# A change to a kernel

A Trainium2 kernel in raw Bass. Each change is traced through the code before it is run; then its result is given, and at the end why.

## The inputs

The reference program's inputs, by name, type and shape:

~~~text
L0_attn_x: float32 [16, 256, 128]
L0_attn_w_attn: float32 [128, 384]
L0_attn_b_attn: float32 [384]
L0_attn_w_proj: float32 [128, 128]
L0_attn_b_proj: float32 [128]
L0_ffn_router_w: float32 [128, 8]
L0_ffn_router_b: float32 [8]
L0_ffn_w1: float32 [8, 128, 1024]
L0_ffn_b1: float32 [8, 1024]
L0_ffn_w2: float32 [8, 512, 128]
L0_ffn_b2: float32 [8, 128]
L1_attn_Wq: float32 [128, 128]
L1_attn_Wk: float32 [128, 128]
L1_attn_Wv: float32 [128, 128]
L1_attn_Wo: float32 [128, 128]
L1_attn_gn_weight: float32 [128]
L1_attn_gn_bias: float32 [128]
L1_ffn_wqkv: float32 [2, 128, 1536]
L1_ffn_q_scale: float32 [2, 64]
L1_ffn_k_scale: float32 [2, 64]
L1_ffn_wo: float32 [2, 512, 128]
L1_ffn_ln_g: float32 [2, 128]
L1_ffn_ln_b: float32 [2, 128]
L1_ffn_w1: float32 [2, 128, 682]
L1_ffn_b1: float32 [2, 682]
L1_ffn_w2: float32 [2, 341, 128]
L1_ffn_b2: float32 [2, 128]
~~~

## The kernel

This version passes the check below. Parts that the changes do not touch are left out, as marked.

~~~python
import numpy as np
from contextlib import ExitStack
from dataclasses import dataclass
from typing import Callable
import concourse.bass as bass
from concourse import mybir
F32 = mybir.dt.float32
BF16 = mybir.dt.bfloat16
ACT = mybir.ActivationFunctionType
ALU = mybir.AluOpType
AX = mybir.AxisListType
P = 128
B, T = 16, 256
# ... lines 14 to 19 left out
EPS = 1e-5
# ... lines 21 to 35 left out
class Stage:
    sync: Callable
    tensor: Callable
    scalar: Callable
    vector: Callable
    gpsimd: Callable
    there: Callable
    free: Callable
def nothing(eng):
    pass
def in_one_block(nc, stages):
    with nc.Block() as block:
        @block.sync
        def _(sp):
            for st in stages:
                st.sync(sp)
        @block.tensor
        def _(pe):
            for st in stages:
                st.tensor(pe)
        @block.scalar
        def _(act):
            for st in stages:
                st.scalar(act)
        @block.vector
        def _(dve):
            for st in stages:
                st.vector(dve)
        @block.gpsimd
        def _(pool):
            for st in stages:
                st.gpsimd(pool)
def runs(u, total):
    return not isinstance(u, int) or 0 <= u < total
def is_first(u):
    return isinstance(u, int) and u == 0
def at_least(u, n):
    return not isinstance(u, int) or u >= n
def local_attention(nc, g, sem, room, layer, prev, turn=0, load_table=True, tail=None, head=None):
    U = B * CH
    S0, B0, H0 = turn * U, turn * B, turn * 16 * B
    wq, wo, tab = g.l1_wqkv[layer], g.l1_wo[layer], g.l1_tab[layer]
    qk_ps, qkT_ps, pt_ps, z_ps = g.bank[0], g.bank[1], g.bank[5], g.bank[7][:, 0:T]
    v_ps, ol = g.bank[2][:, 0:T], (g.bank[2][:, T:2 * T], g.bank[6][:, 0:T])
    s_ps, s_pair, ls = (g.bank[3], g.bank[4]), g.bank_pair3[:, :, 0:T], g.bank_pair3[:, :, T:T + 2]
    sq, t1, t2, t3, ss, lnn, rn, qk, v, hT = (room[x] for x in ("sq", "t1", "t2", "t3", "ss", "lnn", "rn", "qk", "v", "hT"))
    nm, rl, pr, pt, o0, oT = (room[x] for x in ("nm", "rl", "pr", "pt", "o0", "oT"))
    h_zero, proj_ready, sq_ready = sem("h_zero"), sem("proj_ready"), sem("sq_ready")
    h_there = [sem(f"h_there{k}") for k in range(2)]
    rotated, summed, ss_ready, ln_ready, rn_ready = sem("rotated"), sem("summed"), sem("ss_ready"), sem("ln_ready"), sem("rn_ready")
    scaled, turned, qk_ready, s_ready, nm_ready = sem("scaled"), sem("turned"), sem("qk_ready"), sem("s_ready"), sem("nm_ready")
    p_ready, rl_ready, normed, ptp_ready, pt_ready = sem("p_ready"), sem("rl_ready"), sem("normed"), sem("ptp_ready"), sem("pt_ready")
    vp_ready, v_ready, ol_ready, o0_ready, o_ready = sem("vp_ready"), sem("v_ready"), sem("ol_ready"), sem("o0_ready"), sem("o_ready")
    wo_ready, z_ready, masked = sem("wo_ready"), sem("z_ready"), sem("masked")
    mm = nc.tensor.matmul
    def tokens(x, b):
        return x[:, ds(b * T, T)] if not isinstance(b, int) else x[:, b * T:(b + 1) * T]
    def steps(i):
        for k in range(2):
            for j in range(CH):
                yield CH * (2 * i + k) + j, 2 * i + k, k, j
    def begins(s, only):
        return runs(s, U) and (s == only if only is not None else not (is_first(s) and head is not None))
    def others(engine, eng, s):
        if tail is not None and isinstance(s, int):
            for step, k in tail.get((engine, s), ()):
                if engine == "gpsimd":
                    eng.wait_ge(normed, S0 + min(s - 2, U))
                    eng.wait_ge(scaled, S0 + min(s, U))
                    eng.wait_ge(summed, S0 + min(s + 1, U))
                step(eng, k)
    def sync(sp):
        for b in range(B):
            z, h = tokens(g.z, b), hT[:, b % 2, :]
            if b % 2 == 0:
                prev.there(sp, b // 2)
            if b >= 2:
                sp.wait_ge(vp_ready, S0 + CH * (b - 1))
            sp.dma_start(h[0:64, :], z[0:64, :]).then_inc(h_there[b % 2], 16)
            sp.dma_start(h[64:P, 1:T], z[64:P, 0:T - 1]).then_inc(h_there[b % 2], 16)
    def tensor_body(pe, i, only=None):
        for s, b, k, j in steps(i):
            if not isinstance(s, int):
                for n in (1, 3, 4):
                    pe.compute_val(S0 + s - n)
            if begins(s, only):
                pe.wait_ge(h_there[k], H0 + 32 * (i + 1))
                if is_first(s):
                    if layer == 0:
                        pe.wait_ge(h_zero, turn // 2 + 1)
                    prev.free(pe, 0)
                    pe.wait_ge(g.late_loaded, 16)
                if at_least(s, 1):
                    pe.wait_ge(rotated, S0 + s)
                for t in range(2):
                    ins = mm(qk_ps[:, t * T:(t + 1) * T].rearrange("p (n c) -> p n c", n=2), hT[:, k, t * P:(t + 1) * P], wq[:, 0:2, j, :],
                             start=(t == 0), stop=(t == 1), skip_group_check=True)
                ins.then_inc(proj_ready, 1)
            if only is not None:
                continue
            u = s - 2
            if runs(u, U):
                pe.wait_ge(g.late_loaded, 16)
                pe.wait_ge(qk_ready, S0 + u + 1)
                pe.wait_ge(masked, S0 + u + 1)
                for w, q0, spans in ((0, 0, ((0, 0, WIN),)), (1, LD, ((0, 0, P),)), (0, P, ((P, P, WIN), (P + WIN, WIN, WIN))), (1, P + LD, ((P, P, P),))):
                    for col, k0, n in spans:
                        for h in range(2):
                            r = slice(h * LD, (h + 1) * LD)
                            ins = mm(s_ps[h][w * WIN:(w + 1) * WIN, col:col + n], qk[r, j % 2, q0:q0 + WIN], qk[r, j % 2, T + k0:T + k0 + n],
                                     start=False, stop=True, skip_group_check=True)
                ins.then_inc(s_ready, 1)
            u = s - 4
            if runs(u, U):
                pe.wait_ge(g.late_loaded, 16)
                pe.wait_ge(pt_ready, S0 + u + 1)
                pe.wait_ge(v_ready, S0 + (s if not isinstance(s, int) else min(s, U)))
                if at_least(u, 1):
                    pe.wait_ge(o_ready, S0 + u)
                if is_first(u):
                    prev.free(pe, 6)
                for spans in (((0, P, 0), (0, P + WIN, 0)), ((P, P, 1), (P + WIN, WIN, 1))):
                    for r, (q0, n, tile) in enumerate(spans):
                        rows = slice(r * WIN, (r + 1) * WIN)
                        for h in range(2):
                            ins = mm(ol[r][h * LD:(h + 1) * LD, q0:q0 + n], v[rows, j, tile, h * LD:(h + 1) * LD], pt[rows, j % 2, h, q0:q0 + n],
                                     start=(q0 == 0), stop=True, skip_group_check=True)
                ins.then_inc(ol_ready, 1)
            u = s - 5
            if runs(u, U):
                c = (j - 5) % CH
                pe.wait_ge(o_ready, S0 + u + 1)
                if is_first(u):
                    prev.free(pe, 7)
# ... lines 170 to 186 stand in the diff
                if at_least(s, 1):
                    pe.wait_ge(v_ready, S0 + s)
                if at_least(s, 4):
                    pe.wait_ge(o0_ready, S0 + s - 3)
                for t in range(2):
                    ins = mm(v_ps[:, t * P:(t + 1) * P], hT[:, k, t * P:(t + 1) * P], wq[:, 2, j, :], start=(t == 0), stop=(t == 1), skip_group_check=True)
                ins.then_inc(vp_ready, 1)
            u = s - 1
            if runs(u, U):
                pe.wait_ge(scaled, S0 + u + 1)
                if is_first(u):
                    prev.free(pe, 1)
                if at_least(u, 1):
                    pe.wait_ge(qk_ready, S0 + u)
                for n in range(2):
# ... lines 202 to 207 stand in the diff
    def gpsimd(pool):
        def body(i):
            for s, b, k, j in steps(i):
                u = s - 3
                if runs(u, U):
                    pool.wait_ge(rl_ready, S0 + u + 1)
                    x = pr[:, (j - 3) % 2, :, :].rearrange("p h (t n) -> p (h t) n", t=2)
                    pool.tensor_tensor(x, x, rl[:, (j - 3) % 2, :, :].rearrange("p h t -> p (h t)").unsqueeze(2).to_broadcast([P, 4, P]), ALU.mult).then_inc(normed, 1)
                u = s - 1
                if runs(u, U):
                    pool.wait_ge(rn_ready, S0 + u + 1)
                    pool.wait_ge(summed, S0 + u + 1)
                    x = t3[:, (j - 1) % 2, :].rearrange("p (m d) -> p m d", m=8)
                    pool.tensor_tensor(x, x, rn[:, (j - 1) % 2, :].unsqueeze(2).to_broadcast([P, 8, LD]), ALU.mult).then_inc(scaled, 1)
                if runs(s, U):
                    pool.wait_ge(rotated, S0 + s + 1)
                    if at_least(s, 2):
                        pool.wait_ge(turned, S0 + s - 1)
                    pool.tensor_tensor(t3[:, j % 2, :], t1[:, j % 2, :], t2[:, j % 2, :], ALU.add).then_inc(summed, 1)
                others("gpsimd", pool, s)
        if layer == 0:
            pool.memset(hT[64:P, :, 0:1], 0.0).then_inc(h_zero, 1)
            pool.wait_ge(h_zero, turn // 2 + 1)
        rounds(pool, 1, B // 2 - 1, 2, body)
        pool.wait_ge(normed, S0 + U)
    def scalar_body(act, i, only=None):
        for s, b, k, j in steps(i):
            u = s - 2
            if only is None and runs(u, U):
                act.wait_ge(turned, S0 + u + 1)
# ... lines 238 to 249 stand in the diff
                    act.wait_ge(ss_ready, S0 + s - 1)
# ... lines 251 to 264 stand in the diff
                if at_least(u, 2):
                    act.wait_ge(o_ready, S0 + u - 1)
                act.activation(o0[:, j % 2, :], ol[0], ACT.Copy).then_inc(o0_ready, 1)
            u = s - 2
            if runs(u, U):
                act.wait_ge(nm_ready, S0 + u + 1)
                if at_least(u, 2):
                    act.wait_ge(ptp_ready, S0 + u - 1)
                for h in range(2):
                    for t in range(2):
                        ins = act.activation(pr[:, j % 2, h, t * P:(t + 1) * P], s_ps[h][:, t * P:(t + 1) * P], ACT.Exp,
                                             bias=nm[:, j % 2, h, t:t + 1], accum_out=ls[:, h, t:t + 1])
                ins.then_inc(p_ready, 1)
            if runs(s, U):
                act.wait_ge(vp_ready, S0 + s + 1)
                if at_least(s, 4):
                    act.wait_ge(ol_ready, S0 + s - 3)
                act.activation(v[:, j, :, :].rearrange("p a b -> p (a b)"), v_ps, ACT.Copy).then_inc(v_ready, 1)
            others("scalar", act, s)
    def scalar(act):
        if load_table:
            act.preload_act_table_set(LN_EXP)
        rounds(act, 1, B // 2, 1, lambda i: scalar_body(act, i))
# ... lines 288 to 311 stand in the diff
                dve.tensor_tensor(z, z_ps, z, ALU.add).then_inc(z_ready, 1)
            u = s - 2
            if only is None and runs(u, U):
                dve.wait_ge(s_ready, S0 + u + 1)
                dve.tensor_reduce(nm[:, j % 2, :, :], s_pair.rearrange("p h (t n) -> p h t n", t=2), AX.X, ALU.max, negate=True).then_inc(nm_ready, 1)
            if begins(s, only):
                if is_first(s):
                    dve.wait_ge(g.tabled, 8)
                dve.wait_ge(sq_ready, S0 + s + 1)
                if at_least(s, 2):
                    dve.wait_ge(summed, S0 + s - 1)
                dve.tensor_tensor(t1[:, j % 2, :], qk_ps, tab[:, 0, :], ALU.mult)
                halves = lambda x: x.rearrange("p (m a e) -> p m a e", m=8, a=2)
# ... lines 325 to 336 stand in the diff
    if head is not None:
        head["tensor"] = lambda pe: tensor_body(pe, 0, only=0)
        head["scalar"] = lambda act: scalar_body(act, 0, only=0)
        head["vector"] = lambda dve: vector_body(dve, 0, only=0)
    def there(eng, s):
        eng.wait_ge(z_ready, B0 + 2 * s + 2)
    def free(eng, bank):
        last = (rotated, qk_ready, o_ready, rl_ready, rl_ready, pt_ready, o_ready, z_ready)
        eng.wait_ge(last[bank], B0 + B if bank == 7 else S0 + U)
    return Stage(sync=sync, tensor=tensor, scalar=scalar, vector=vector, gpsimd=gpsimd, there=there, free=free)
IN_TAIL = {("gpsimd", 64): (0,), ("gpsimd", 65): (1,), ("gpsimd", 66): (2,), ("gpsimd", 67): (3,),
           ("tensor", 64): (0,), ("tensor", 66): (1,), ("tensor", 67): (2,), ("tensor", 68): (3,),
           ("scalar", 65): (0,), ("scalar", 67): (1,), ("scalar", 68): (2,), ("scalar", 69): (3,),
           ("vector", 69): (0,), ("vector", 70): (1,)}
def constants():
    f = {}
    eye = np.eye(P, dtype=np.float32)
    f["center"] = eye - np.float32(1 / P)
    f["mean"] = np.full((P, P), 1 / P, np.float32)
    ch = np.arange(P)
    f["tiny"] = np.tile(np.array([2.0 ** 20 * 1e-24, 10 * np.log(2.0), EPS, 0], np.float32), (P, 1))
    f["ones"] = np.ones((P, P), np.float32)
    pos = np.arange(T, dtype=np.float32)
    half = np.arange(0, LD, 2, dtype=np.float32)
    inv = (1.0 / np.float32(10000.0) ** (half / np.float32(LD))).astype(np.float32)
    ang = (pos[:, None] * inv[None]).astype(np.float32).astype(np.float64)
    base = ((half + 0.4 * LD) / (1.4 * LD)).astype(np.float64)
    power = (pos - T // 2) / float(WIN // 2)
    sc = base[None] ** power[:, None].astype(np.float64)
    e = np.arange(LD) % (LD // 2)
    sign = np.where(np.arange(LD) < LD // 2, -1.0, 1.0)[None]
    c, s, x = np.cos(ang)[:, e], np.sin(ang)[:, e] * sign, sc[:, e]
    by_tile = lambda m: m.reshape(2, P, LD).transpose(1, 0, 2)
    f["l1_base"] = np.stack([np.stack([by_tile(m * x * 8.0), by_tile(m / x)], 2) for m in (c, s)], 1)
    d8 = ch % SD
    inv8 = (1.0 / np.float32(10000.0) ** (np.arange(0, SD, 2, dtype=np.float32) / np.float32(SD))).astype(np.float32)
    ang8 = (pos[:, None] * inv8[None]).astype(np.float32).astype(np.float64)
    c, s = np.cos(ang8)[:, d8 // 2].T, np.sin(ang8)[:, d8 // 2].T * np.where(d8 % 2 == 0, -1.0, 1.0)[:, None]
    r8 = SD ** -0.5
    f["l0_tab"] = np.stack([np.concatenate([c * r8, c], 1), np.concatenate([s * r8, s], 1)], 1)
    c, s = np.cos(ang8)[:, d8 % 4].T, np.sin(ang8)[:, d8 % 4].T * np.where(d8 < 4, -1.0, 1.0)[:, None]
    gam = 1.0 - 2.0 ** (-5.0 - (ch // SD)[:, None])
    up, down = gam ** pos[None].astype(np.float64) * r8, gam ** -pos[None].astype(np.float64)
    f["r1_tab"] = np.stack([np.concatenate([c * up, c * down], 1), np.concatenate([s * up, s * down], 1)], 1)
    f["head_center"] = eye - (ch[:, None] // SD == ch[None] // SD) / SD
    f["head_mean"] = (ch[:, None] // SD == ch[None] // SD) / SD
    b = {}
    b["before"] = (ch[:, None] < ch[None]).astype(np.float32)
    b["ones16"] = np.ones((P, P), np.float32)
    b["ident"] = eye
    f["ident32"] = eye
    seen = np.triu(np.ones((P, P)))
    f["tri_01"] = np.concatenate([seen, seen], 1)
    f["own8"] = (ch[:, None] % 32 // SD == np.arange(4)[None]).astype(np.float32)
    b["tri_q"] = np.concatenate([1 - seen.T, np.zeros((P, P)), 1 - seen.T], 1) * -FAR
    f["spare"] = N + 1 + np.arange(BLOCKS)[None] * P + np.arange(P)[:, None]
    f["row_of"] = np.arange(P)[:, None] * TILES
    f["tile_of"] = np.tile(1 + np.arange(TILES), (P, 1))
    f["row_in_block"] = np.tile(np.arange(P), (P, 1))
    f["below8"] = np.tile((np.arange(EX)[None] < np.arange(EX)[:, None]).reshape(1, -1), (P, 1))
    f["down8"] = np.tile(8.0 - np.arange(8), (P, 1))
    f["block_of"] = np.tile(np.arange(BLOCKS), (P, 1))
    q, n = np.arange(P)[:, None], np.arange(P)[None]
    own_first = np.where((q < WIN) & (n >= WIN), P + q - n, q - n)
    b["band_q"] = np.where((np.concatenate([q - n, own_first], 1) >= 0) & (np.concatenate([q - n, own_first], 1) <= WIN), 0, MASKED)
    f = {k: np.ascontiguousarray(v.reshape(P, -1), np.float32) for k, v in f.items()}
    b = {k: v.reshape(P, -1) for k, v in b.items()}
    return f, b
def layer_norm(nc, g, sem, room, src, dst, center, mean, shift=False, gain=None, bias=None, load=None, prev=None, load_table=True, turn=0, shifted=0, gained=0, feed=None, banks=((0, 1, 2, 3), (4, 5)), within=None, then=None):
    W = 2 * T
    U = N // W
    NB, VB = len(banks[0]), len(banks[1])
    LAG = 2
    FED = 4
    S0, SH0, G0 = turn * U, shifted * U, gained * U
    sq, lnv, rstd = (room[x] for x in ("norm_sq", "norm_lnv", "norm_rstd"))
    h_zero, h_low, h_ready, c_ready, sq_ready = sem("h_zero"), sem("h_low"), sem("h_ready"), sem("c_ready"), sem("sq_ready")
    var_ready, ln_ready, r_ready, normed_ready, done = sem("var_ready"), sem("ln_ready"), sem("r_ready"), sem("normed_ready"), sem("done")
    cb, vb = ([g.bank[k] for k in ks] for ks in banks)
    begun = dict(tensor=0, scalar=0, vector=0, gpsimd=0)
# ... lines 417 to 440 left out
    def tensor_step(pe, s):
# ... lines 442 to 457 left out
        if u >= 0:
            pe.wait_ge(sq_ready, S0 + u + 1)
            if u < VB and prev is not None:
                prev.free(pe, banks[1][u])
            if u >= VB:
                pe.wait_ge(ln_ready, S0 + u - VB + 1)
            nc.tensor.matmul(vb[u % VB], mean, sq[:, u % NB, :], start=True, stop=True).then_inc(var_ready, 1)
# ... lines 465 to 471 left out
    def scalar_step(act, s):
        u = s - LAG
        if u >= 0:
# ... lines 475 to 477 left out
            act.activation(lnv[:, u % 2, :], vb[u % VB], ACT.Ln, bias=g.tiny[:, 2:3]).then_inc(ln_ready, 1)
        if s < U:
# ... lines 480 to 482 left out
            act.activation(sq[:, s % NB, :], cb[s % NB], ACT.Square).then_inc(sq_ready, 1)
        if u >= 0:
            act.wait_ge(ln_ready, S0 + u + 1)
            if u >= NB:
                act.wait_ge(normed_ready, S0 + u - NB + 1)
            act.activation(rstd[:, u % NB, :], lnv[:, u % 2, :], ACT.Exp, scale=-0.5).then_inc(r_ready, 1)
# ... lines 489 to 495 left out
    def vector_step(dve, u):
# ... lines 497 to 500 left out
        if gain is not None:
            dve.wait_ge(normed_ready, S0 + u + 1)
            dve.tensor_scalar(part(dst, u), part(dst, u), gain, bias, ALU.mult, ALU.add).then_inc(done, 1)
# ... lines 504 to 513 left out
        for (engine, at), ks in within["when"].items():
# ... lines 515 to 518 left out
    def free(eng, bank):
        if bank in banks[0]:
            eng.wait_ge(normed_ready, S0 + U - NB + banks[0].index(bank) + 1)
        elif bank in banks[1]:
            eng.wait_ge(ln_ready, S0 + U - VB + banks[1].index(bank) + 1)
        elif feed is not None:
            feed.free(eng, bank)
        elif prev is not None:
            prev.free(eng, bank)
    return Stage(sync=sync, tensor=tensor, scalar=scalar, vector=vector, gpsimd=gpsimd, there=there, free=free)
def gated_ffn(nc, g, sem, room, layer, last, prev, turn=0, then=None):
    W = 2 * T
    U = N // W
    NC = len(HCH)
    S0 = turn * U
# ... lines 534 to 543 left out
    def tensor(pe):
        def body(i):
            for j in range(2):
                s = 2 * i + j
                if runs(s, U):
                    prev.there(pe, s)
                    for c, (c0, n) in enumerate(HCH):
                        if is_first(s):
# ... lines 552 to 573 left out
    def scalar(act):
        def body(i):
            for j in range(2):
                s = 2 * i + j
                if runs(s, U):
                    for c, (c0, n) in enumerate(HCH):
                        act.wait_ge(up_ready, NC * S0 + NC * s + c + 1)
                        act.activation(gl[0:n, c, :], bank(s, c, 1)[0:n], ACT.Gelu, bias=b1[0:n, NC + c:NC + c + 1]).then_inc(gl_ready, 1)
# ... lines 582 to 585 left out
    def vector(dve):
        def body(i):
            for j in range(2):
                s = 2 * i + j
                if runs(s, U):
                    for c, (c0, n) in enumerate(HCH):
# ... lines 592 to 594 left out
                        dve.scalar_tensor_tensor(y[0:n, j, c, :], bank(s, c, 0)[0:n], b1[0:n, c:c + 1], gl[0:n, c, :], ALU.add, ALU.mult).then_inc(y_ready, 1)
# ... lines 596 to 598 left out
                if runs(u, U):
                    dve.wait_ge(down_ready, S0 + u + 1)
                    dve.scalar_tensor_tensor(part(g.z, u), g.bank[down_bank[1 - j]], b2, part(g.z, u), ALU.add, ALU.add).then_inc(z_ready, 1)
                    if last:
                        dve.wait_ge(z_ready, S0 + u + 1)
                        dve.scalar_tensor_tensor(part(g.x, u), part(g.z, u), 0.5, part(g.x, u), ALU.mult, ALU.add).then_inc(x_ready, 1)
# ... lines 605 to 607 left out
    def free(eng, bank):
        if bank in down_bank:
            eng.wait_ge(z_ready, S0 + U - 1 + down_bank.index(bank))
        else:
            eng.wait_ge(y_ready, NC * S0 + NC * U)
# ... lines 613 to 621 left out
def store(nc, g, x_out, stored, prev):
    W = 2 * T
# ... lines 624 to 629 left out
def layers(nc, g, begin, late, l0_tab, r1_tab, x_out, stored):
    W = 2 * T
    with ExitStack() as ctx:
# ... lines 633 to 645 left out
        att = dict(sq=[2, 2 * T], t1=[2, 2 * T], t2=[2, 2 * T], t3=[2, 2 * T], ss=[2, 8], lnn=[2, 8], rn=[2, 8], qk=[2, 2 * T], v=[CH, 2, P],
                   nm=[2, 2, 2], rl=[2, 2, 2], pr=[2, 2, T], pt=[2, 2, T], o0=[2, T], oT=[2, T], hT=[2, T], y=[2, len(HCH), W])
        ret = dict(hT=[T], turn=[2 * T], qk=[2, 2 * T], kz=[2, 4, T], vm=[2, 2, 4 * (P + SD)], vn=[P], kt=[P], st=[2, P], t1=[2 * T], t2=[2 * T])
        norm = dict(norm_sq=[4, W], norm_lnv=[2, W], norm_rstd=[4, W])
        moe = dict(sq=[4, W], lnv=[2, W], rstd=[4, W], room=[TILES * P])
# ... lines 651 to 661 left out
        ss_room.update(carve(space, dict(pr=[4, 2, TRI]))[0])
# ... lines 663 to 668 left out
        def half(prev, n, feed):
# ... lines 670 to 672 left out
            for l in range(2):
                tail = dict(when=IN_TAIL)
                out.append(local_attention(nc, g, of("att"), room, l, out[-1], turn=2 * n + l, load_table=False, tail=tail, head=heads[l]))
                out.append(layer_norm(nc, g, of("norm"), room, g.z, g.hn, g.center, g.mean, shift=True, gain=g.l1_gain[:, l:l + 1], bias=g.l1_bias[:, l:l + 1],
# ... lines 677 to 682 left out
        stages.append(small_head_softmax(nc, g, of("ss"), ss_room, g.l0_w.rearrange("p (n c) -> p n c", n=3), l0_tab, g.l0_qkv_b, stages[-1],
# ... lines 684 to 691 left out
        stages.append(layer_norm(nc, g, of("norm"), room, g.hn, g.hn, g.head_center, g.head_mean, gain=g.r1_gain, bias=g.r1_bias,
# ... lines 693 to 703 left out
def project_residual(nc, g, sem, w, bias, banks, prev, turn):
    W = 2 * T
    S0 = turn * (N // W)
# ... lines 707 to 716 left out
    def vector(dve, s):
        dve.wait_ge(out_ready, S0 + s + 1)
        if bias is None:
            dve.tensor_tensor(part(g.x, s), g.bank[banks[s % 2]], part(g.x, s), ALU.add).then_inc(x_ready, 1)
        else:
            dve.scalar_tensor_tensor(part(g.x, s), g.bank[banks[s % 2]], bias, part(g.x, s), ALU.add, ALU.add).then_inc(x_ready, 1)
    def there(eng, s):
        eng.wait_ge(x_ready, S0 + s + 1)
    def free(eng, bank):
        if bank in banks:
            eng.wait_ge(x_ready, S0 + N // W - 1 + banks.index(bank))
        else:
            prev.free(eng, bank)
# ... lines 730 to 733 left out
def small_head_softmax(nc, g, sem, room, w, tab, bias, prev, room_free):
    U = B * EACH
    SLOTS = 4
    head_ps, ol = g.bank[0], g.bank[1][:, 0:T]
    s_ps = ((g.bank[2], g.bank[3]), (g.bank[4], g.bank[5]))
    pt_ps = (g.bank[6], g.bank[7])
    hT, xb, turn, qk, qz, vm, nm, ls, rl, pr = (room[x] for x in ("hT", "xb", "turn", "qk", "qz", "vm", "nm", "ls", "rl", "pr"))
    pt = g.z[:, 0:SLOTS * 2 * TRI].rearrange("p (s h n) -> p s h n", s=SLOTS, h=2)
    t1, t2 = (g.z[:, 8 * TRI + n * 2 * T:8 * TRI + (n + 1) * 2 * T] for n in range(2))
    names = ("v_zero", "h_ready", "proj_ready", "xb_ready", "vp_ready", "v_ready", "swapped", "turned", "qk_ready", "qz_ready",
             "s_ready", "nm_ready", "p_ready", "rl_ready", "normed", "pt_ready", "pt_low", "pt_high", "pv_ready", "out_ready")
    (v_zero, h_ready, proj_ready, xb_ready, vp_ready, v_ready, swapped, turned, qk_ready, qz_ready,
     s_ready, nm_ready, p_ready, rl_ready, normed, pt_ready, pt_low, pt_high, pv_ready, out_ready) = (sem(x) for x in names)
# ... lines 747 to 758 left out
    def tensor(pe):
        def project(b):
            if at_least(b, 1):
                pe.wait_ge(v_ready, b)
            if is_first(b):
# ... lines 764 to 776 left out
        def body(i):
            for s, b, k, e in steps(i):
# ... lines 779 to 799 left out
                if runs(u, U):
                    kk, ee = place(k, e, 3)
                    pe.wait_ge(normed, u + 1)
                    if is_first(u):
# ... lines 804 to 808 left out
                    for h in range(2):
                        for c in range(3):
                            ins = nc.tensor.transpose(pt_ps[h][:, c * P:(c + 1) * P], pr[:, ee % SLOTS, h, c * P:(c + 1) * P], g.ident32)
                    ins.then_inc(pt_ready, 1)
                u = s - 5
                if e % 2 and runs(u, U):
# ... lines 815 to 818 left out
                    if ee == 0:
                        pe.wait_ge(v_ready, b + 1)
                        if is_first(u):
# ... lines 822 to 824 left out
                    for q0, col, n, kt in ((0, 0, T, 0), (P, T, P, 1)):
                        for q in range(4):
                            cs = slice(32 * q, 32 * q + 32)
                            ins = mm(ol[cs, q0:q0 + n], vm[:, kk, kt, jj * P + 32 * q:jj * P + 32 * q + 32], pt[:, (ee + q // 2) % SLOTS, q % 2, col:col + n],
# ... lines 829 to 833 left out
    def gpsimd(pool):
        def carry(b):
            if at_least(b, 1):
                pool.wait_ge(vp_ready, b)
            if is_first(b):
# ... lines 839 to 843 left out
        def total(b, k):
# ... lines 845 to 847 left out
            pool.tensor_tensor(qk[:, k, :], t1[:, :], t2[:, :], ALU.add).then_inc(qk_ready, 1)
            pool.wait_ge(qk_ready, b + 1)
        def body(i):
            for s, b, k, e in steps(i):
                u = s - 1
                if runs(u, U):
                    kk, ee = place(k, e, 1)
                    pool.wait_ge(rl_ready, u + 1)
                    for t, (c0, c1) in enumerate(((0, P), (P, TRI))):
                        x = pr[:, ee % SLOTS, :, c0:c1]
                        ins = pool.tensor_tensor(x, x, rl[:, ee % 2, t, :].unsqueeze(2).to_broadcast([P, 2, c1 - c0]), ALU.mult)
                    ins.then_inc(normed, 1)
# ... lines 860 to 870 left out
    def scalar(act):
        act.wait_ge(v_zero, 1)
        def biased(b):
# ... lines 874 to 876 left out
            for n in range(2):
                cs = slice(n * T, (n + 1) * T)
                ins = act.activation(xb[:, cs], head_ps[:, cs], ACT.Identity, bias=bias[:, n:n + 1])
# ... lines 880 to 889 left out
        def body(i):
            for s, b, k, e in steps(i):
                u = s - 1
                if runs(u, U):
                    kk, ee = place(k, e, 1)
                    act.wait_ge(nm_ready, u + 1)
                    for t, (c0, c1) in enumerate(((0, P), (P, TRI))):
                        for h in range(2):
                            x = pr[:, ee % SLOTS, h, c0:c1]
                            ins = act.activation(x, x, ACT.Exp, scale=-1.0, bias=nm[:, ee % 2, t, h:h + 1], accum_out=ls[:, ee % 2, t, h:h + 1])
                    ins.then_inc(p_ready, 1)
# ... lines 901 to 905 left out
                if e == 4 and runs(b - 1, B):
                    act.wait_ge(pv_ready, 4 * b)
                    act.activation(tokens(g.hn, b - 1), ol, ACT.Identity, bias=bias[:, 2:3]).then_inc(out_ready, 1)
                u = s - 3
                if runs(u, U):
                    kk, ee = place(k, e, 3)
                    act.wait_ge(pt_ready, u + 1)
                    if at_least(u, 4):
                        act.wait_ge(pv_ready, 4 * of(b, e, 3) + ee // 2 - 1)
                    act.activation(pt[:, ee % SLOTS, 1, :], pt_ps[1][:, 0:TRI], ACT.Copy).then_inc(pt_high, 1)
# ... lines 916 to 918 left out
    def vector(dve):
# ... lines 920 to 934 left out
        def body(i):
            for s, b, k, e in steps(i):
                if runs(s, U):
# ... lines 938 to 942 left out
                    if at_least(s, 2):
                        dve.wait_ge(p_ready, s - 1)
                    if at_least(s, 4):
                        dve.wait_ge(pt_ready, s - 3)
                    for t, (c0, c1) in enumerate(((0, P), (P, TRI))):
                        for h in range(2):
                            ins = dve.tensor_tensor_reduce(pr[:, e % SLOTS, h, c0:c1], s_ps[e % 2][h][:, c0:c1], g.tri_q[:, c0:c1], -1.0, FAR,
                                                           ALU.add, ALU.min, nm[:, e % 2, t, h:h + 1])
                    ins.then_inc(nm_ready, 1)
                u = s - 1
                if runs(u, U):
                    kk, ee = place(k, e, 1)
                    dve.wait_ge(p_ready, u + 1)
                    if at_least(u, 2):
                        dve.wait_ge(normed, u - 1)
                    dve.reciprocal(rl[:, ee % 2, :, :], ls[:, ee % 2, :, :]).then_inc(rl_ready, 1)
                u = s - 3
                if runs(u, U):
                    kk, ee = place(k, e, 3)
                    dve.wait_ge(pt_ready, u + 1)
                    if at_least(u, 4):
                        dve.wait_ge(pv_ready, 4 * of(b, e, 3) + ee // 2 - 1)
                    dve.tensor_copy(pt[:, ee % SLOTS, 0, :], pt_ps[0][:, 0:TRI]).then_inc(pt_low, 1)
# ... lines 966 to 984 left out
    def free(eng, bank):
        last = ((turned, B), (out_ready, B), (nm_ready, U), (nm_ready, U), (nm_ready, U), (nm_ready, U), (pt_low, U), (pt_high, U))
        eng.wait_ge(*last[bank])
    return Stage(sync=nothing, tensor=tensor, scalar=scalar, vector=vector, gpsimd=gpsimd, there=there, free=free)
def retention(nc, g, sem, room, w, tab, prev, room_free):
    ROUNDS = 2
# ... lines 991 to 993 left out
    ol = (g.bank[2], g.bank[7])
    hT, turn, qk, kz, vm, vn, kt, st, t1, t2 = (room[x] for x in ("hT", "turn", "qk", "kz", "vm", "vn", "kt", "st", "t1", "t2"))
    pr = g.z[:, :].rearrange("p (r j q n) -> p r j q n", r=ROUNDS, j=2, q=4)
    names = ("v_zero", "h_ready", "proj_ready", "vp_ready", "v_ready", "turned", "t2_ready", "qk_ready", "kz_ready", "ktp_ready", "kt_ready",
             "stp_ready", "st_ready", "s_ready", "p_ready", "last_there", "p_last", "pv_ready", "ol_ready", "out_ready")
    (v_zero, h_ready, proj_ready, vp_ready, v_ready, turned, t2_ready, qk_ready, kz_ready, ktp_ready, kt_ready,
     stp_ready, st_ready, s_ready, p_ready, last_there, p_last, pv_ready, ol_ready, out_ready) = (sem(x) for x in names)
# ... lines 1001 to 1007 left out
    def tensor(pe):
        def project(b):
            if at_least(b, 1):
                pe.wait_ge(turned, b)
            if is_first(b):
# ... lines 1013 to 1019 left out
        def values(b):
            pe.wait_ge(h_ready, b + 1)
            if is_first(b):
# ... lines 1023 to 1028 left out
        def keys_by_token(b, k):
            pe.wait_ge(qk_ready, b + 1)
            pe.wait_ge(v_ready, b + 1)
            nc.tensor.transpose(kt_ps, qk[:, k, T:T + P], g.ident32).then_inc(ktp_ready, 1)
# ... lines 1033 to 1035 left out
        def body(i):
            for s, b, k, r in steps(i):
                if r == 0 and runs(b, B):
                    keys_by_token(b, k)
                if runs(b, B):
                    pe.wait_ge(kz_ready, 4 * b + 2 * r + 2)
                    if is_first(s):
                        for bank in range(3, 7):
                            prev.free(pe, bank)
                    if at_least(s, 1):
                        pe.wait_ge(p_ready, 2 * s)
# ... lines 1047 to 1058 left out
                if runs(bb, B):
                    pe.wait_ge(p_ready, 2 * s)
# ... lines 1061 to 1067 left out
                    for jl in range(2):
                        jj = 2 * rr + jl
                        for t in range(2):
                            for q in range(4):
                                ins = mm(ol[kk][32 * q:32 * q + 32, t * P:(t + 1) * P], vm[:, kk, t, jj * P + 32 * q:jj * P + 32 * q + 32],
                                         pr[:, rr, jl, q, t * P:(t + 1) * P], start=(jj == 0 and t == 0), stop=False, skip_group_check=True)
                        ins.then_inc(pv_ready, 1)
                    if rr == 1:
                        pe.wait_ge(st_ready, bb + 1)
                        mm(ol[kk][:, P:T], st[:, kk, :], qk[:, kk, P:T], start=False, stop=True, skip_group_check=True).then_inc(ol_ready, 1)
# ... lines 1078 to 1085 left out
    def gpsimd(pool):
        def carry(b):
            if at_least(b, 1):
                pool.wait_ge(vp_ready, b)
            if is_first(b):
# ... lines 1091 to 1095 left out
        def rotate(b, k):
# ... lines 1097 to 1101 left out
            pool.tensor_tensor(qk[:, k, :], t1[:, :], t2[:, :], ALU.add).then_inc(qk_ready, 1)
            pool.wait_ge(qk_ready, b + 1)
        def last_group(s, r):
            pool.wait_ge(last_there, s + 1)
            x = pr[:, r, :, 3, :]
# ... lines 1107 to 1125 left out
    def scalar(act):
# ... lines 1127 to 1135 left out
        def keys(b, k, jj):
# ... lines 1137 to 1139 left out
            act.activation(kz[:, k, jj, :], qk[:, k, T:2 * T], ACT.Copy, scale=g.own8[:, jj:jj + 1]).then_inc(kz_ready, 1)
# ... lines 1141 to 1145 left out
        def last_group(s, r):
# ... lines 1147 to 1149 left out
            act.activation(pr[:, r, :, 3, :], s_ps_last.rearrange("p (j n) -> p j n", j=2), ACT.Copy).then_inc(last_there, 1)
        def body(i):
            for s, b, k, r in steps(i):
# ... lines 1153 to 1156 left out
                if r == 0 and runs(b - 1, B):
                    act.wait_ge(ol_ready, b)
                    act.activation(tokens(g.hn, b - 1), ol[1 - k][:, 0:T], ACT.Copy).then_inc(out_ready, 1)
# ... lines 1160 to 1168 left out
    def vector(dve):
# ... lines 1170 to 1175 left out
        def state(b, k):
# ... lines 1177 to 1179 left out
            dve.scalar_tensor_tensor(st[:, k, :], st_ps, float(SD), g.head_mean, ALU.mult, ALU.mult).then_inc(st_ready, 1)
        def body(i):
            for s, b, k, r in steps(i):
                if runs(b, B):
# ... lines 1184 to 1186 left out
                    for jl in range(2):
                        dve.tensor_tensor(pr[:, r, jl, 0:3, :], g.bank_trio3[:, :, jl * T:(jl + 1) * T], g.tri_01.unsqueeze(1).to_broadcast([P, 3, T]), ALU.mult).then_inc(p_ready, 1)
# ... lines 1189 to 1197 left out
    def free(eng, bank):
        last = {0: (turned, B), 1: (st_ready, B), 2: (out_ready, B), 6: (last_there, 2 * B), 7: (out_ready, B)}
        eng.wait_ge(*last.get(bank, (p_ready, 4 * B)))
# ... lines 1201 to 1204 left out
def norm_and_route(nc, g, sem, sb, turn, begin=None, feed=None):
    W = 2 * T
    U = N // W
# ... lines 1208 to 1215 left out
    S0, G0, ONE = (turn - 1) * U, (turn - 1) * len(GROUPS), turn - 1
    FED = (3, 6, 8)
    loads, arrived, rest_there = begin if begin is not None else (None, None, nothing)
    sq, lnv, rstd = sb("sq", [P, 4, W]), sb("lnv", [P, 2, W]), sb("rstd", [P, 4, W])
# ... lines 1220 to 1235 left out
    names = ("c_ready", "sq_ready", "var_ready", "ln_ready", "r_ready", "normed_ready", "xt_ps", "xt_ready", "logits_ready", "logged",
             "onehot_ready", "taken_ready", "rank_ready", "rank_read", "low_ready", "row_ready", "last_row_ready", "count_ready", "in_block_ready", "by_row", "by_tile", "ids_ps",
             "step", "table_ready", "ids_ready", "targets_ready")
    (c_ready, sq_ready, var_ready, ln_ready, r_ready, normed_ready, xt_ps, xt_ready, logits_ready, logged,
# ... lines 1240 to 1254 left out
    def tensor(pe):
        mm = nc.tensor.matmul
        for s in range(U + 5):
# ... lines 1258 to 1270 left out
            if 0 <= u < U:
                pe.wait_ge(sq_ready, S0 + u + 1)
                if u < 2 and feed is not None:
                    feed.free(pe, NB + u)
                if u >= 2:
                    pe.wait_ge(ln_ready, S0 + u - 1)
                mm(vb[u % 2], g.mean, sq[:, u % 4, :], start=True, stop=True).then_inc(var_ready, 1)
            u = s - 3
            if 0 <= u < U:
# ... lines 1280 to 1288 left out
                for k in range(PER):
                    t = PER * u + k
                    ins = nc.tensor.transpose(xt_bank[:, k * P:(k + 1) * P], g.hn[:, t * P:(t + 1) * P], g.ident32)
# ... lines 1292 to 1326 left out
    def scalar(act):
        if begin is not None:
            act.preload_act_table_set(LN_EXP)
        for s in range(U + 4):
# ... lines 1331 to 1335 left out
            if 0 <= u < U:
# ... lines 1337 to 1339 left out
                act.activation(lnv[:, u % 2, :], vb[u % 2], ACT.Ln, bias=g.tiny[:, 2:3]).then_inc(ln_ready, 1)
            if s < U:
# ... lines 1342 to 1344 left out
                act.activation(sq[:, s % 4, :], cb[s % NB], ACT.Square).then_inc(sq_ready, 1)
            if 0 <= u < U:
                act.wait_ge(ln_ready, S0 + u + 1)
                if u >= 4:
                    act.wait_ge(normed_ready, S0 + u - 3)
                act.activation(rstd[:, u % 4, :], lnv[:, u % 2, :], ACT.Exp, scale=-0.5).then_inc(r_ready, 1)
        for c in range(TILES // CHUNK):
            act.wait_ge(in_block_ready, ONE * (TILES // CHUNK) + c + 1)
            ts = slice(c * CHUNK, (c + 1) * CHUNK)
            act.activation(counted[:, ts, 0, :], in_block[:, ts, :], ACT.Copy, scale=g.row_of[:, 0:1]).then_inc(by_row, 1)
    def vector(dve):
# ... lines 1356 to 1360 left out
        def choose(n):
# ... lines 1362 to 1368 left out
            dve.tensor_tensor(lg, lg_ps[:, 0:k, :], each(g.router_b), ALU.add).then_inc(logged, 1)
            dve.wait_ge(logged, G0 + n + 1)
            link(dve.reduce_max(top[:, 0:k], lg, AX.X))
            link(dve.tensor_tensor(sc, lg, one(top[:, 0:k]), ALU.is_equal))
            link(dve.tensor_tensor(sc, sc, each(g.down8), ALU.mult))
            link(dve.reduce_max(top2[:, 0:k], sc, AX.X))
            dve.tensor_tensor(onehot[:, t0:t1, :], sc, one(top2[:, 0:k]), ALU.is_equal).then_inc(onehot_ready, 1)
            link(dve.tensor_tensor(count[:, 0:k, :], sc, one(top2[:, 0:k]), ALU.is_equal))
            link(dve.reduce_sum(added[:, :], count[:, 0:k, :].rearrange("p t e -> p e t"), AX.X))
            dve.tensor_tensor(taken[:, n + 1, :], taken[:, n, :], added[:, :], ALU.add).then_inc(taken_ready, 1)
            dve.wait_ge(taken_ready, G0 + n + 1)
        def place(n):
# ... lines 1381 to 1386 left out
            link(dve.reduce_sum(pos[:, t0:t1], total[:, 0:k, :], AX.X))
# ... lines 1388 to 1390 left out
            dve.scalar_tensor_tensor(low[:, t0:t1], whole[:, t0:t1], -float(P), pos[:, t0:t1], ALU.mult, ALU.add).then_inc(low_ready, 1)
        def first_blocks():
            dve.wait_ge(count_ready, ONE + 1)
            link(dve.tensor_scalar(full[:, :], count_ps, float(P - 1), None, ALU.add))
# ... lines 1395 to 1398 left out
            link(dve.reduce_sum(begins[:, :], below[:, :, :], AX.X))
            dve.tensor_tensor(ends[:, :], begins[:, :], full[:, :], ALU.add)
            link(dve.tensor_tensor(total[:, :, :], onehot[:, :, :], begins[:, :].unsqueeze(1).to_broadcast([P, TILES, EX]), ALU.mult))
            link(dve.reduce_sum(high[:, :], total[:, :, :], AX.X))
# ... lines 1403 to 1420 left out
        link(dve.tensor_tensor(high[:, :], high[:, :], whole[:, :], ALU.add))
# ... lines 1422 to 1431 left out
        link(dve.reduce_sum(owned[:, :], owner[:, :, :], AX.X))
        link(dve.tensor_scalar(owned[:, :], owned[:, :], float(EX - 1), None, ALU.min))
        dve.tensor_copy(g.block_expert[:, :], owned[:, :]).then_inc(table_ready, 1)
        dve.wait_ge(ids_ps, ONE + 1)
        link(dve.reduce_sum(found[:, :], id_ps.rearrange("p a s -> p s a"), AX.X))
        dve.tensor_scalar(g.ids[:, :], found[:, :], -1.0, 0.0, ALU.add, ALU.max).then_inc(ids_ready, 1)
        link(dve.scalar_tensor_tensor(empty[:, :], found[:, :], 0.0, g.spare, ALU.is_equal, ALU.mult))
        dve.scalar_tensor_tensor(g.targets[:, :], found[:, :], -1.0, empty[:, :], ALU.add, ALU.add).then_inc(targets_ready, 1)
# ... lines 1440 to 1457 left out
def experts(nc, g, sem, turn, prev, listed, aimed):
    WC = FH // P
    U = N // (2 * T)
    UP, DOWN = 2 * FH + 2 * WC, FH + P
    DEEP, LAG = 4, 7
    S0 = (turn - 1) * BLOCKS
# ... lines 1464 to 1498 left out
    def tensor(pe):
# ... lines 1500 to 1505 left out
        for s in range(BLOCKS + 2):
            if s < BLOCKS:
# ... lines 1508 to 1510 left out
                nc.tensor.transpose(g.bank[0][:, 0:P], xb[:, s % DEEP, :], g.ident32).then_inc(xT_ps, 1)
# ... lines 1512 to 1530 left out
    def scalar(act):
# ... lines 1532 to 1540 left out
        for s in range(BLOCKS + 1):
# ... lines 1542 to 1547 left out
            if u >= 0:
# ... lines 1549 to 1552 left out
                for c in range(WC):
                    at = 2 * FH + WC + c
                    ins = act.activation(sg[:, m, c * P:(c + 1) * P], g_ps[m][:, c * P:(c + 1) * P], ACT.Sigmoid, bias=w_up[u % 3][:, at:at + 1])
# ... lines 1556 to 1558 left out
    def vector(dve):
# ... lines 1560 to 1562 left out
        for s in range(BLOCKS + 3):
            u, m = s - 3, (s - 3) % 2
            if u >= 0:
# ... lines 1566 to 1568 left out
                dve.tensor_tensor(out[:, u % DEEP, :], down_ps[m][:, 0:P], w_down[m][:, FH:DOWN], ALU.add).then_inc(out_ready, 1)
            u, m = s - 1, (s - 1) % 2
            if 0 <= u < BLOCKS:
# ... lines 1572 to 1577 left out
                for c in range(WC):
                    cs = slice(c * P, (c + 1) * P)
                    ins = dve.scalar_tensor_tensor(y[:, m, cs], a_ps[m][:, cs], w_up[u % 3][:, 2 * FH + c:2 * FH + c + 1], sg[:, m, cs], ALU.add, ALU.mult)
# ... lines 1581 to 1585 left out
def collect(nc, g, sem, turn, prev):
    Q = TILES // 4
    S0 = (turn - 1) * Q
# ... lines 1589 to 1596 left out
    def tensor(pe, q):
# ... lines 1598 to 1600 left out
        for k in range(4):
            ins = nc.tensor.transpose(g.bank[banks[q % 2]][:, k * P:(k + 1) * P], yt[:, 4 * q + k, :], g.ident32)
        ins.then_inc(turned, 1)
    def vector(dve, q):
        dve.wait_ge(turned, S0 + q + 1)
        x = g.x[:, q * 4 * P:(q + 1) * 4 * P]
        dve.scalar_tensor_tensor(x, g.bank[banks[q % 2]], 0.5, x, ALU.mult, ALU.add).then_inc(x_ready, 1)
    def there(eng, q):
        eng.wait_ge(x_ready, S0 + q + 1)
    def free(eng, bank):
        if bank in banks:
            eng.wait_ge(x_ready, S0 + Q - 1 + banks.index(bank))
# ... lines 1613 to 1626 left out
FIRST = ("center", "mean", "tiny")
COMMON = tuple(k for k in WEIGHTS if k not in EARLY + LATE)
def program(nc, x_in, common_in, early_in, late_in, const_in, const16_in, x_out):
    f, b = constants()
    f, b = ({k: v.shape[1] for k, v in c.items()} for c in (f, b))
    with ExitStack() as ctx:
# ... lines 1633 to 1643 left out
        g.tiny = c32["tiny"]
# ... lines 1645 to 1649 left out
        g.before, g.ones16 = c16["before"], c16["ones16"]
        g.ident32 = c32["ident32"]
# ... lines 1652 to 1684 left out
        psum = ctx.enter_context(nc.psum_tensor("psum", [P, 8, 512], F32))
        g.bank = [psum[:, k, :] for k in range(8)]
# ... lines 1687 to 1801 left out
~~~

## The check

Each version is built for the chip and then run in the instruction-level simulator with its race detector on. The run must end, and the outputs must be finite and agree with the reference within bounds. A version can fail by a data race, a semaphore race, a deadlock, NaN or inf, wrong values, a read of memory that it has not written, or a refusal by the build. The simulator fills memory that was never written with NaN and refuses most reads of bytes that still belong to an earlier tile.

## Change 1, to the kernel above

~~~diff
--- before.py
+++ after.py
@@ -170,17 +170,6 @@
                 if c == 0 and at_least(u, CH):
                     pe.wait_ge(z_ready, B0 + b - 1)
                 mm(z_ps, wo[:, c, :], oT[:, (j - 5) % 2, :], start=(c == 0), stop=(c == CH - 1), skip_group_check=True).then_inc(wo_ready, 1)
-            u = s - 3
-            if runs(u, U):
-                pe.wait_ge(normed, S0 + u + 1)
-                if is_first(u):
-                    prev.free(pe, 5)
-                if at_least(u, 1):
-                    pe.wait_ge(pt_ready, S0 + u)
-                for h in range(2):
-                    for t in range(2):
-                        ins = nc.tensor.transpose(pt_ps[:, h * T + t * P:h * T + (t + 1) * P], pr[:, (j - 3) % 2, h, t * P:(t + 1) * P], g.ident32)
-                ins.then_inc(ptp_ready, 1)
             if runs(s, U):
                 if is_first(s):
                     prev.free(pe, 2)
@@ -202,6 +191,17 @@
                     for t in range(2):
                         ins = nc.tensor.transpose(qkT_ps[:, n * T + t * P:n * T + (t + 1) * P], t3[:, (j - 1) % 2, t * T + n * P:t * T + (n + 1) * P], g.ident32)
                 ins.then_inc(turned, 1)
+            u = s - 3
+            if runs(u, U):
+                pe.wait_ge(normed, S0 + u + 1)
+                if is_first(u):
+                    prev.free(pe, 5)
+                if at_least(u, 1):
+                    pe.wait_ge(pt_ready, S0 + u)
+                for h in range(2):
+                    for t in range(2):
+                        ins = nc.tensor.transpose(pt_ps[:, h * T + t * P:h * T + (t + 1) * P], pr[:, (j - 3) % 2, h, t * P:(t + 1) * P], g.ident32)
+                ins.then_inc(ptp_ready, 1)
             others("tensor", pe, s)
     def tensor(pe):
         rounds(pe, 1, B // 2, 1, lambda i: tensor_body(pe, i))
@@ -238,12 +238,22 @@
                 if at_least(u, 2):
                     act.wait_ge(s_ready, S0 + u - 1)
                 act.activation(qk[:, j % 2, :], qkT_ps, ACT.Copy).then_inc(qk_ready, 1)
+            u = s - 1
+            if only is None and runs(u, U):
+                act.wait_ge(ss_ready, S0 + u + 1)
+                act.activation(lnn[:, (j - 1) % 2, :], ss[:, (j - 1) % 2, :], ACT.Ln, scale=float(2 ** 20), bias=g.tiny[:, 0:1]).then_inc(ln_ready, 1)
             u = s - 4
             if only is None and runs(u, U):
                 act.wait_ge(ptp_ready, S0 + u + 1)
                 if at_least(u, 2):
                     act.wait_ge(ol_ready, S0 + u - 1)
                 act.activation(pt[:, j % 2, :, :].rearrange("p h n -> p (h n)"), pt_ps, ACT.Copy).then_inc(pt_ready, 1)
+            u = s - 1
+            if only is None and runs(u, U):
+                act.wait_ge(ln_ready, S0 + u + 1)
+                if at_least(u, 2):
+                    act.wait_ge(scaled, S0 + u - 1)
+                act.activation(rn[:, (j - 1) % 2, :], lnn[:, (j - 1) % 2, :], ACT.Exp, scale=-0.5, bias=g.tiny[:, 1:2]).then_inc(rn_ready, 1)
             if begins(s, only):
                 act.wait_ge(proj_ready, S0 + s + 1)
                 if at_least(s, 2):
@@ -251,14 +261,6 @@
                 act.activation(sq[:, j % 2, :], qk_ps, ACT.Square).then_inc(sq_ready, 1)
             if only is not None:
                 continue
-            u = s - 1
-            if runs(u, U):
-                act.wait_ge(ss_ready, S0 + u + 1)
-                act.activation(lnn[:, (j - 1) % 2, :], ss[:, (j - 1) % 2, :], ACT.Ln, scale=float(2 ** 20), bias=g.tiny[:, 0:1]).then_inc(ln_ready, 1)
-                act.wait_ge(ln_ready, S0 + u + 1)
-                if at_least(u, 2):
-                    act.wait_ge(scaled, S0 + u - 1)
-                act.activation(rn[:, (j - 1) % 2, :], lnn[:, (j - 1) % 2, :], ACT.Exp, scale=-0.5, bias=g.tiny[:, 1:2]).then_inc(rn_ready, 1)
             u = s - 4
             if runs(u, U):
                 act.wait_ge(ol_ready, S0 + u + 1)
@@ -288,24 +290,32 @@
     band = g.band_q.unsqueeze(1).to_broadcast([P, 2, BAND])
     def vector_body(dve, i, only=None):
         for s, b, k, j in steps(i):
+            u = s - 1
+            if only is None and runs(u, U):
+                dve.wait_ge(sq_ready, S0 + u + 1)
+                if at_least(u, 2):
+                    dve.wait_ge(ln_ready, S0 + u - 1)
+                dve.tensor_reduce(ss[:, (j - 1) % 2, :], sq[:, (j - 1) % 2, :].rearrange("p (m d) -> p m d", m=8), AX.X, ALU.add).then_inc(ss_ready, 1)
+            u = s - 2
+            if only is None and runs(u, U):
+                if is_first(u):
+                    prev.free(dve, 3)
+                    prev.free(dve, 4)
+                if at_least(u, 1):
+                    dve.wait_ge(p_ready, S0 + u)
+                dve.tensor_copy(s_pair, band).then_inc(masked, 1)
             u = s - 3
             if only is None and runs(u, U):
                 dve.wait_ge(p_ready, S0 + u + 1)
                 if at_least(u, 2):
                     dve.wait_ge(normed, S0 + u - 1)
                 dve.reciprocal(rl[:, (j - 3) % 2, :, :], ls).then_inc(rl_ready, 1)
-            u = s - 2
+            u = s - 5
             if only is None and runs(u, U):
-                if is_first(u):
-                    prev.free(dve, 3)
-                    prev.free(dve, 4)
-                dve.tensor_copy(s_pair, band).then_inc(masked, 1)
-            u = s - 1
-            if only is None and runs(u, U):
-                dve.wait_ge(sq_ready, S0 + u + 1)
+                dve.wait_ge(o0_ready, S0 + u + 1)
                 if at_least(u, 2):
-                    dve.wait_ge(ln_ready, S0 + u - 1)
-                dve.tensor_reduce(ss[:, (j - 1) % 2, :], sq[:, (j - 1) % 2, :].rearrange("p (m d) -> p m d", m=8), AX.X, ALU.add).then_inc(ss_ready, 1)
+                    dve.wait_ge(wo_ready, S0 + u - 1)
+                dve.tensor_tensor(oT[:, (j - 5) % 2, :], ol[1], o0[:, (j - 5) % 2, :], ALU.add).then_inc(o_ready, 1)
             if only is None and j == 1 and runs(b - 2, B):
                 dve.wait_ge(wo_ready, S0 + CH * (b - 1))
                 z = tokens(g.z, b - 2)
@@ -325,12 +335,6 @@
                 dve.tensor_tensor(halves(t2[:, j % 2, :]), halves(qk_ps)[:, :, ::-1, :], halves(tab[:, 1, :]), ALU.mult).then_inc(rotated, 1)
             if only is not None:
                 continue
-            u = s - 4
-            if runs(u, U):
-                dve.wait_ge(o0_ready, S0 + u + 1)
-                if at_least(u, 2):
-                    dve.wait_ge(wo_ready, S0 + u - 1)
-                dve.tensor_tensor(oT[:, j % 2, :], ol[1], o0[:, j % 2, :], ALU.add).then_inc(o_ready, 1)
             others("vector", dve, s)
     def vector(dve):
         rounds(dve, 1, B // 2, 1, lambda i: vector_body(dve, i))
~~~

### Trace

1. Hunks in diff order.
- H1/H2: the PE block u=s-3 (transposes `pr` to `pt_ps`, bank 5; waits `normed`, `pt_ready`; increments `ptp_ready`) moves to the end of the step.
- H3/H4: on ACT, Ln (`ss` to `lnn`) moves before the `pt` copy; Exp (`lnn` to `rn`) moves after it; both now precede Square.
- H5: the DVE order becomes `ss` reduce, mask copy into `s_pair` (new wait `p_ready >= S0+u`), reciprocal of `ls`, `oT` add (u=s-5).
- H6: the old `oT` add (u=s-4, end of step) is removed.

2. Bank layout. `s_pair = g.bank_pair3[:, :, 0:T]` and `ls = g.bank_pair3[:, :, T:T+2]`, beside `s_ps = (g.bank[3], g.bank[4])`. The definition of `bank_pair3` is left out; name and use put both in banks 3 and 4. `ls` is single-buffered: columns 256 and 257 of each bank.

3. The old chain. In DVE step s the reciprocal for u=s-3 came first, then the mask copy `.then_inc(masked)` for u=s-2. PE scores for u=s-2 run after `pe.wait_ge(masked, S0+u+1)`. So `masked` came from an instruction queued behind the reciprocal, which placed the read of `ls` ahead of PE's writes to banks 3 and 4.

4. The new chain, S0=0, s=3. DVE: mask copy (u=1) waits `p_ready >= 1`, so Exp(0) has finished reading the scores; it raises `masked` to 2. Next the reciprocal (u=0) waits `p_ready >= 1`, already met, and reads `ls` in banks 3 and 4. PE step 3, u=1: waits `qk_ready >= 2` and `masked >= 2`, then matmuls write `s_ps[0]`, `s_ps[1]`. Does PE wait for the reciprocal? Its other waits before that point are `rotated >= 3`, raised in DVE step 2, `h_there` and `late_loaded`. `normed >= 1`, which follows `rl_ready >= 1`, is waited on only later in PE step 3. `qk_ready >= 2` comes from the first ACT instruction of step 3, behind `turned >= 2` from PE step 2; no `rl_ready` lies in that chain. Both instructions are released by the same mask copy, and nothing orders them.

5. Consequence. The columns differ (256-257 against columns below 256), but the partitions overlap across all quadrants. The Trainium skill, PSUM — Partial Sum Buffer, states that a TensorE write and a VectorE read in one bank and quadrant collide even at disjoint columns, and that PSUM is to be guarded by bank. At s=20 the same holds: reciprocal(17) also waits `normed >= 16`, PE scores(18) wait `masked >= 19`, no edge between them. The last pair is s=U+1: reciprocal(U-2) against scores(U-1). The missing edge is structural on every such step.

6. Byte overlap on `ls`: does Exp(u+1) overwrite it before reciprocal(u) reads? Exp(s-2) waits `nm_ready >= s-1`, raised by the max reduce later in DVE step s, behind the reciprocal in the queue. That closes the ACT write.

7. `oT` add shifted to u=s-5, slot `(j-5)%2`. Producer: `o0[:, j%2]` written at ACT step u+4; the reader at step u+5 uses the same parity with CH even (U=64 from `IN_TAIL`, B=16, CH=4). `o0_ready >= u+1` covers `o0`, and through `ol_ready` also `ol[1]`. PE `ol`(s-4) waits `o_ready >= s-4`, now raised in DVE step s before the max reduce. It needs `o0_ready >= s-4` (ACT step s-1) and `wo_ready >= s-6` (PE step s-2); no cycle forms. The last add needs s=U+4, the same step as PE's `wo`(U-1); the DVE bounds match PE's `rounds(.., 1, B//2, 1, ..)`. Bank 2: add reads bank 6, so no new sharing arises.

8. ACT reorder for cycles. Ln(s-1) waits `ss_ready >= s`, the first DVE instruction of step s, needing `sq_ready >= s` from ACT step s-1. The `pt` copy (s-4) waits `ptp_ready >= s-3`, raised at the end of PE step s-1. That block waits `normed >= s-3` (Pool step s-1, first instruction, behind reciprocal in DVE step s-1) and `pt_ready >= s-4` (ACT step s-1). All point backwards. `lnn` slot reuse: Exp(u-2) is earlier on ACT than Square(u), whose `sq_ready` the `ss` reduce waits for before it raises the `ss_ready >= u+1` that Ln(u) waits for, and `scaled >= u-1` guards `rn`.

9. With `only=0`, the moved blocks carry `only is None`, so the head call skips them. The `z` add at j==1 waits `wo_ready >= CH*(b-1)`, from PE step s-1, which needs `o_ready` of DVE step s-1; met.

10. `pr` slot reuse: Exp(u) waits `ptp_ready >= u-1`, PE end of step u+1; unchanged count, still reachable.

11. Weighing. No deadlock, illegal operand or index error appears. The one fault is step 4: the reciprocal's read of `ls` is unordered against PE score writes in banks 3 and 4, first at s=3. Values would likely be right in simulation; a pass needs the detector to go by bytes only. The forecast is a PSUM bank conflict reported as a data race.

Verdict before the run: it fails with a data race (chance of passing: 30 in 100).

### Result

The version failed with a data race.

~~~text
PsumBankConflict: PSUM bank conflict (core 0): PE WRITE(psum) and the earlier DVE READ(psum) both use PSUM bank 3, partitions 0-31, and nothing orders them: the earlier instruction is DVE instruction #2127 and engine PE is only synchronized with DVE instructions through #2126.
Prior Instruction I-17774 : DVE Reciprocal wait:S[att_p_ready]>=1 out=[dt.float32@space_set+6200:[[12864, 128], [1, 4]]] in=[dt.float32@psum_set+1792:[[4096, 128], [512, 2], [1, 2]]]  update:S[att_rl_ready]++1
Current Instruction I-3893 :  PE Matmult wait:S[att_masked]>=2 out=[dt.float32@psum_set+1536:[[4096, 64], [1, 64]]] in=[dt.float32@space_set+4912:[[12864, 64], [1, 64]], dt.float32@space_set+4656:[[12864, 64], [1, 64]]] start_tensor_calc=False stop_tensor_calc=True tile_size=(64, 64) tile_position=(0, 0) 
~~~

## Trying a fix

Step 4 found this fault: DVE #2127, the reciprocal, reads `ls` in bank 3, while PE's `att_masked>=2` synchronizes only through #2126, the mask copy. A repair must put that read under `masked`; reciprocal before mask does so without another wait, keeping the early `ss` reduce.

~~~diff
--- before.py
+++ after.py
@@ -297,4 +297,10 @@
                     dve.wait_ge(ln_ready, S0 + u - 1)
                 dve.tensor_reduce(ss[:, (j - 1) % 2, :], sq[:, (j - 1) % 2, :].rearrange("p (m d) -> p m d", m=8), AX.X, ALU.add).then_inc(ss_ready, 1)
+            u = s - 3
+            if only is None and runs(u, U):
+                dve.wait_ge(p_ready, S0 + u + 1)
+                if at_least(u, 2):
+                    dve.wait_ge(normed, S0 + u - 1)
+                dve.reciprocal(rl[:, (j - 3) % 2, :, :], ls).then_inc(rl_ready, 1)
             u = s - 2
             if only is None and runs(u, U):
@@ -305,10 +311,4 @@
                     dve.wait_ge(p_ready, S0 + u)
                 dve.tensor_copy(s_pair, band).then_inc(masked, 1)
-            u = s - 3
-            if only is None and runs(u, U):
-                dve.wait_ge(p_ready, S0 + u + 1)
-                if at_least(u, 2):
-                    dve.wait_ge(normed, S0 + u - 1)
-                dve.reciprocal(rl[:, (j - 3) % 2, :, :], ls).then_inc(rl_ready, 1)
             u = s - 5
             if only is None and runs(u, U):
~~~

In each step the reciprocal for `s - 3` again precedes the mask copy for `s - 2`, so PE's `masked` wait covers its read in banks 3 and 4. `masked` now also follows `normed >= S0 + s - 4`, which Pool raises in step s-1, so no cycle forms. The remaining risk is a second fault hidden so far, most likely in the tail, where `o_ready` arrives a DVE step later and some lines are left out. Chance of passing: 83 in 100.

The patched version passed the check.

The run confirms that the conflict is gone; the patched version was not run on a chip. The patch cures the fault: the read of `ls` completes before `masked` rises. It gives up the mask copy's place ahead of the reciprocal, so the copy also waits on `normed`. An explicit wait on PE before the scores, on `rl_ready`, would order the pair too, so "must put that read under `masked`" is too strong. "which Pool raises in step s-1" is false: that `normed` count comes in step s-2.

## Why change 1 failed

The Trainium skill, PSUM — Partial Sum Buffer, decides the case: two engines must not use one bank and quadrant at once, even at disjoint columns. Before the change the queue order, reciprocal ahead of mask copy, let `masked` cover the read.

A run on a chip would go wrong whenever the two overlap (not run): that page reports a `PSUM_COLLISION` error, status 1004, and mostly wrong data for a colliding reader, which here could reach `rl`.

The trace in hindsight. Steps 4 and 5 decided it and hold: step 4 the unordered pair, step 5 the bank rule. Step 2 guessed the layout of the left-out `bank_pair3`; the message's offsets 1536 and 1792 with step 512 confirm banks 3 and 4, columns 256-257. Step 7 inferred CH=4 and U=64, and relied on the left-out `rounds`. The doubt in step 11 is settled: the detector reports the pair by bank and quadrant although the bytes differ. Step 9 is false in one part: the moved PE block carries no `only is None`; the head call skips it through the earlier `if only is not None: continue`. The trace named no second fault, and the patched version showed none.

To carry over. When instructions are reordered within one engine's queue, list for each incremented semaphore the earlier instructions it implicitly covered. Check that any read or write now queued behind the increment is still ordered against other engines' conflicting accesses: in SBUF by bytes, in PSUM by bank and quadrant, not by column.
